# Loop order of the fourth adjacency product in the softmax-aggregation layers, with the tile-stepping helper and the second-weight load adjusted to match

A Trainium2 kernel in raw Bass, reviewed for correctness before it was run.

## The reference

~~~python
import numpy as np
import jax
import jax.numpy as jnp
def _softmax(x, axis=-1):
    return jax.nn.softmax(x, axis=axis)
def _gelu(x):
    return jax.nn.gelu(x, approximate=True)
def _silu(x):
    return jax.nn.silu(x)
def _sigmoid(x):
    return jax.nn.sigmoid(x)
def _layernorm(x, axis=-1, eps=1e-05):
    m = jnp.mean(x, axis=axis, keepdims=True)
    v = jnp.var(x, axis=axis, keepdims=True)
    return (x - m) / jnp.sqrt(v + eps)
def _scatter_add(tgt, idx, src, axis=0):
    return tgt.at[idx].add(src)
def _segment_sum(src, seg, n):
    return jax.ops.segment_sum(src, seg, n)
kernel_name = 'mk_gnn_resnorm_d4_gnn_r32_0ad430'
def setup_inputs(seed: int=0):
    np.random.seed(seed)
    _w = jnp.asarray
    def _rec_inputs():
        import jax
        import jax.numpy as jnp
        _gk = jax.random.key(seed)
        x = -0.0003713 + 1 * jax.random.normal(jax.random.fold_in(_gk, 1), (3125, 128), jnp.float32)
        _s = jax.random.randint(jax.random.fold_in(_gk, 2), (25000,), 0, 3125, jnp.int32)
        _d = jax.random.randint(jax.random.fold_in(_gk, 3), (25000,), 0, 3125, jnp.int32)
        _loop = jnp.arange(3125, dtype=jnp.int32)
        src = jnp.concatenate([_s, _d, _loop])
        dst = jnp.concatenate([_d, _s, _loop])
        _o = jnp.argsort(dst, stable=True)
        src = src[_o]
        dst = dst[_o]
        edge_attr_20 = jax.random.uniform(jax.random.fold_in(_gk, 12), (53125, 20), jnp.float32, 0.0, 1)
        edge_attr_64 = -9.77346e-05 + 0.999888 * jax.random.normal(jax.random.fold_in(_gk, 13), (53125, 64), jnp.float32)
        edge_weight = jax.random.uniform(jax.random.fold_in(_gk, 15), (53125,), jnp.float32, 0.0, 0.999998)
        return (x, src, dst, edge_attr_20, edge_attr_64, edge_weight)
    x, src, dst, edge_attr_20, edge_attr_64, edge_weight = _rec_inputs()
    def _L0_gnn_setup():
        import jax, jax.numpy as jnp
        import numpy as np
        N_NODES = 3125
        N_EDGES = 50000
        D = 128
        L = 4
        H = 32
        BN_EPS = 1e-05
        def _bn(x, g, b):
            m = jnp.mean(x, axis=0)
            v = jnp.var(x, axis=0)
            return g * (x - m) * jax.lax.rsqrt(v + BN_EPS) + b
        key = jax.random.key(seed)
        ks = jax.random.split(key, 8)
        X = jax.random.normal(ks[0], (N_NODES, D), dtype=jnp.float32)
        edge_index = jax.random.randint(ks[1], (2, N_EDGES), 0, N_NODES, dtype=jnp.int64)
        eps = jax.random.normal(ks[2], (L,), dtype=jnp.float32)
        W1 = jax.random.normal(ks[3], (L, H, D), dtype=jnp.float32) * 0.1
        W2 = jax.random.normal(ks[4], (L, H, H), dtype=jnp.float32) * 0.1
        W3 = jax.random.normal(ks[5], (L, D, H), dtype=jnp.float32) * 0.1
        return {'X': X, 'edge_index': edge_index, 'eps': eps, 'W1': W1, 'b1': jnp.zeros((L, H), jnp.float32), 'g1': jnp.ones((L, H), jnp.float32), 'bt1': jnp.zeros((L, H), jnp.float32), 'W2': W2, 'b2': jnp.zeros((L, H), jnp.float32), 'g2': jnp.ones((L, H), jnp.float32), 'bt2': jnp.zeros((L, H), jnp.float32), 'W3': W3, 'b3': jnp.zeros((L, D), jnp.float32)}
    _L0_gnn_all = _L0_gnn_setup()
    _L0_gnn_in = {k: v for k, v in _L0_gnn_all.items() if k in ('eps', 'W1', 'b1', 'g1', 'bt1', 'W2', 'b2', 'g2', 'bt2', 'W3', 'b3')}
    del _L0_gnn_all
    def _L1_gnn_setup():
        import jax, jax.numpy as jnp
        import numpy as np
        N_NODES = 50000
        N_EDGES = 25000
        D_NODE = 128
        D_EDGE = 64
        D_HID = 128
        D_OUT = 128
        def _linear_params(key, fan_in, fan_out):
            k1, k2 = jax.random.split(key)
            bound = 1.0 / np.sqrt(fan_in)
            W = jax.random.uniform(k1, (fan_out, fan_in), jnp.float32, -bound, bound)
            b = jax.random.uniform(k2, (fan_out,), jnp.float32, -bound, bound)
            return (W, b)
        key = jax.random.key(seed)
        ks = jax.random.split(key, 8)
        node_features = jax.random.normal(ks[0], (N_NODES, D_NODE), jnp.float32)
        edge_features = jax.random.normal(ks[1], (N_EDGES, D_EDGE), jnp.float32)
        edge_index = jax.random.randint(ks[2], (2, N_EDGES), 0, N_NODES, jnp.int64)
        W1, b1 = _linear_params(ks[3], 2 * D_NODE + D_EDGE, D_HID)
        W2, b2 = _linear_params(ks[4], D_HID, D_HID)
        U1, c1 = _linear_params(ks[5], D_NODE + D_HID, D_HID)
        U2, c2 = _linear_params(ks[6], D_HID, D_OUT)
        return {'node_features': node_features, 'edge_features': edge_features, 'edge_index': edge_index, 'W1': W1, 'b1': b1, 'W2': W2, 'b2': b2, 'U1': U1, 'c1': c1, 'U2': U2, 'c2': c2}
    _L1_gnn_all = _L1_gnn_setup()
    _L1_gnn_in = {k: v for k, v in _L1_gnn_all.items() if k in ('W1', 'b1', 'W2', 'b2', 'U1', 'c1', 'U2', 'c2')}
    del _L1_gnn_all
    def _L2_gnn_setup():
        import jax, jax.numpy as jnp
        import numpy as np
        N, E, H = (50000, 25000, 128)
        N_AGGR, HID2 = (3, 256)
        EPS_MSG, EPS_BN, EPS_SM = (1e-07, 1e-05, 1e-16)
        def _segment_softmax(logits, seg, num_segments):
            m = jax.ops.segment_max(logits, seg, num_segments=num_segments)
            m = jnp.where(jnp.isfinite(m), m, 0.0)
            e = jnp.exp(logits - m[seg])
            s = jax.ops.segment_sum(e, seg, num_segments=num_segments)
            return e / (s[seg] + EPS_SM)
        def _genconv(x, src, dst, W1, W2, gamma, beta, t):
            n = x.shape[0]
            msg = jax.nn.relu(x[src]) + EPS_MSG
            w = _segment_softmax(msg * t, dst, n)
            aggr = jax.ops.segment_sum(msg * w, dst, num_segments=n)
            h = x + aggr
            h = h @ W1
            mu = h.mean(axis=0)
            var = h.var(axis=0)
            h = (h - mu) * jax.lax.rsqrt(var + EPS_BN) * gamma + beta
            h = jax.nn.relu(h)
            return h @ W2
        key = jax.random.key(seed)
        ks = jax.random.split(key, 6)
        x_hat = jax.random.normal(ks[0], (N, H), jnp.float32)
        edge_index = jax.random.randint(ks[1], (2, E), 0, N)
        W1 = jax.random.normal(ks[2], (N_AGGR, H, HID2), jnp.float32) / np.sqrt(H).astype(np.float32)
        W2 = jax.random.normal(ks[3], (N_AGGR, HID2, H), jnp.float32) / np.sqrt(HID2).astype(np.float32)
        gamma = jnp.ones((N_AGGR, HID2), jnp.float32)
        beta = jnp.zeros((N_AGGR, HID2), jnp.float32)
        t = jnp.ones((N_AGGR,), jnp.float32)
        return {'x_hat': x_hat, 'edge_index': edge_index, 'W1': W1, 'W2': W2, 'gamma': gamma, 'beta': beta, 't': t}
    _L2_gnn_all = _L2_gnn_setup()
    _L2_gnn_in = {k: v for k, v in _L2_gnn_all.items() if k in ('W1', 'W2', 'gamma', 'beta', 't')}
    del _L2_gnn_all
    def _L3_gnn_setup():
        import jax, jax.numpy as jnp
        import numpy as np
        import math
        LOG2 = math.log(2.0)
        def shifted_softplus(x):
            return jax.nn.softplus(x) - LOG2
        key = jax.random.key(seed)
        ks = jax.random.split(key, 12)
        n_atoms, n_pairs = (1250, 20000)
        d_basis, d_filt, n_rbf = (128, 128, 20)
        x = jax.random.normal(ks[0], (n_atoms, d_basis), dtype=jnp.float32)
        f_ij = jax.random.uniform(ks[1], (n_pairs, n_rbf), dtype=jnp.float32)
        idx_i = jax.random.randint(ks[2], (n_pairs,), 0, n_atoms)
        idx_j = jax.random.randint(ks[3], (n_pairs,), 0, n_atoms)
        rcut_ij = jax.random.uniform(ks[4], (n_pairs,), dtype=jnp.float32)
        s_in = 1.0 / math.sqrt(d_basis)
        s_f = 1.0 / math.sqrt(n_rbf)
        s_out = 1.0 / math.sqrt(d_filt)
        W_in = jax.random.uniform(ks[5], (d_filt, d_basis), minval=-s_in, maxval=s_in)
        b_in = jax.random.uniform(ks[6], (d_filt,), minval=-s_in, maxval=s_in)
        W_f = jax.random.uniform(ks[7], (d_filt, n_rbf), minval=-s_f, maxval=s_f)
        b_f = jax.random.uniform(ks[8], (d_filt,), minval=-s_f, maxval=s_f)
        W_out = jax.random.uniform(ks[9], (d_basis, d_filt), minval=-s_out, maxval=s_out)
        b_out = jax.random.uniform(ks[10], (d_basis,), minval=-s_out, maxval=s_out)
        return {'x': x, 'f_ij': f_ij, 'idx_i': idx_i, 'idx_j': idx_j, 'rcut_ij': rcut_ij, 'W_in': W_in, 'b_in': b_in, 'W_f': W_f, 'b_f': b_f, 'W_out': W_out, 'b_out': b_out}
    _L3_gnn_all = _L3_gnn_setup()
    _L3_gnn_in = {k: v for k, v in _L3_gnn_all.items() if k in ('W_in', 'b_in', 'W_f', 'b_f', 'W_out', 'b_out')}
    del _L3_gnn_all
    return {'x': x, 'src': src, 'dst': dst, 'edge_attr_20': edge_attr_20, 'edge_attr_64': edge_attr_64, 'edge_weight': edge_weight, 'L0_gnn_eps': _L0_gnn_in['eps'], 'L0_gnn_W1': _L0_gnn_in['W1'], 'L0_gnn_b1': _L0_gnn_in['b1'], 'L0_gnn_g1': _L0_gnn_in['g1'], 'L0_gnn_bt1': _L0_gnn_in['bt1'], 'L0_gnn_W2': _L0_gnn_in['W2'], 'L0_gnn_b2': _L0_gnn_in['b2'], 'L0_gnn_g2': _L0_gnn_in['g2'], 'L0_gnn_bt2': _L0_gnn_in['bt2'], 'L0_gnn_W3': _L0_gnn_in['W3'], 'L0_gnn_b3': _L0_gnn_in['b3'], 'L1_gnn_W1': _L1_gnn_in['W1'], 'L1_gnn_b1': _L1_gnn_in['b1'], 'L1_gnn_W2': _L1_gnn_in['W2'], 'L1_gnn_b2': _L1_gnn_in['b2'], 'L1_gnn_U1': _L1_gnn_in['U1'], 'L1_gnn_c1': _L1_gnn_in['c1'], 'L1_gnn_U2': _L1_gnn_in['U2'], 'L1_gnn_c2': _L1_gnn_in['c2'], 'L2_gnn_W1': _L2_gnn_in['W1'], 'L2_gnn_W2': _L2_gnn_in['W2'], 'L2_gnn_gamma': _L2_gnn_in['gamma'], 'L2_gnn_beta': _L2_gnn_in['beta'], 'L2_gnn_t': _L2_gnn_in['t'], 'L3_gnn_W_in': _L3_gnn_in['W_in'], 'L3_gnn_b_in': _L3_gnn_in['b_in'], 'L3_gnn_W_f': _L3_gnn_in['W_f'], 'L3_gnn_b_f': _L3_gnn_in['b_f'], 'L3_gnn_W_out': _L3_gnn_in['W_out'], 'L3_gnn_b_out': _L3_gnn_in['b_out']}
def reference(x, src, dst, edge_attr_20, edge_attr_64, edge_weight, L0_gnn_eps, L0_gnn_W1, L0_gnn_b1, L0_gnn_g1, L0_gnn_bt1, L0_gnn_W2, L0_gnn_b2, L0_gnn_g2, L0_gnn_bt2, L0_gnn_W3, L0_gnn_b3, L1_gnn_W1, L1_gnn_b1, L1_gnn_W2, L1_gnn_b2, L1_gnn_U1, L1_gnn_c1, L1_gnn_U2, L1_gnn_c2, L2_gnn_W1, L2_gnn_W2, L2_gnn_gamma, L2_gnn_beta, L2_gnn_t, L3_gnn_W_in, L3_gnn_b_in, L3_gnn_W_f, L3_gnn_b_f, L3_gnn_W_out, L3_gnn_b_out):
    import jax
    import jax.numpy as jnp
    def _L0_gnn_ref(X, edge_index, eps, W1, b1, g1, bt1, W2, b2, g2, bt2, W3, b3):
        import jax, jax.numpy as jnp
        import numpy as np
        N_NODES = 3125
        N_EDGES = 50000
        D = 128
        L = 4
        H = 32
        BN_EPS = 1e-05
        def _bn(x, g, b):
            m = jnp.mean(x, axis=0)
            v = jnp.var(x, axis=0)
            return g * (x - m) * jax.lax.rsqrt(v + BN_EPS) + b
        src, dst = (edge_index[0], edge_index[1])
        for l in range(L):
            S = jax.ops.segment_sum(X[src], dst, num_segments=N_NODES)
            Z = (1.0 + eps[l]) * X + S
            h = jax.nn.relu(_bn(Z @ W1[l].T + b1[l], g1[l], bt1[l]))
            h = jax.nn.relu(_bn(h @ W2[l].T + b2[l], g2[l], bt2[l]))
            X = h @ W3[l].T + b3[l]
        return X
    def _L1_gnn_ref(node_features, edge_features, edge_index, W1, b1, W2, b2, U1, c1, U2, c2):
        import jax, jax.numpy as jnp
        import numpy as np
        N_NODES = 50000
        N_EDGES = 25000
        D_NODE = 128
        D_EDGE = 64
        D_HID = 128
        D_OUT = 128
        def _linear_params(key, fan_in, fan_out):
            k1, k2 = jax.random.split(key)
            bound = 1.0 / np.sqrt(fan_in)
            W = jax.random.uniform(k1, (fan_out, fan_in), jnp.float32, -bound, bound)
            b = jax.random.uniform(k2, (fan_out,), jnp.float32, -bound, bound)
            return (W, b)
        row, col = (edge_index[0], edge_index[1])
        msg_in = jnp.concatenate([node_features[row], node_features[col], edge_features], axis=1)
        h = jax.nn.relu(msg_in @ W1.T + b1)
        messages = h @ W2.T + b2
        agg = jax.ops.segment_sum(messages, col, num_segments=node_features.shape[0])
        upd_in = jnp.concatenate([node_features, agg], axis=1)
        g = jax.nn.relu(upd_in @ U1.T + c1)
        return g @ U2.T + c2
    def _L2_gnn_ref(x_hat, edge_index, W1, W2, gamma, beta, t):
        import jax, jax.numpy as jnp
        import numpy as np
        N, E, H = (50000, 25000, 128)
        N_AGGR, HID2 = (3, 256)
        EPS_MSG, EPS_BN, EPS_SM = (1e-07, 1e-05, 1e-16)
        def _segment_softmax(logits, seg, num_segments):
            m = jax.ops.segment_max(logits, seg, num_segments=num_segments)
            m = jnp.where(jnp.isfinite(m), m, 0.0)
            e = jnp.exp(logits - m[seg])
            s = jax.ops.segment_sum(e, seg, num_segments=num_segments)
            return e / (s[seg] + EPS_SM)
        def _genconv(x, src, dst, W1, W2, gamma, beta, t):
            n = x.shape[0]
            msg = jax.nn.relu(x[src]) + EPS_MSG
            w = _segment_softmax(msg * t, dst, n)
            aggr = jax.ops.segment_sum(msg * w, dst, num_segments=n)
            h = x + aggr
            h = h @ W1
            mu = h.mean(axis=0)
            var = h.var(axis=0)
            h = (h - mu) * jax.lax.rsqrt(var + EPS_BN) * gamma + beta
            h = jax.nn.relu(h)
            return h @ W2
        src, dst = (edge_index[0], edge_index[1])
        h = x_hat
        for l in range(N_AGGR):
            h = _genconv(h, src, dst, W1[l], W2[l], gamma[l], beta[l], t[l])
            h = jax.nn.relu(h)
        return h
    def _L3_gnn_ref(x, f_ij, idx_i, idx_j, rcut_ij, W_in, b_in, W_f, b_f, W_out, b_out):
        import jax, jax.numpy as jnp
        import numpy as np
        import math
        LOG2 = math.log(2.0)
        def shifted_softplus(x):
            return jax.nn.softplus(x) - LOG2
        n_atoms = x.shape[0]
        h = x @ W_in.T + b_in
        Wij = shifted_softplus(f_ij @ W_f.T + b_f) * rcut_ij[:, None]
        x_ij = h[idx_j] * Wij
        agg = jax.ops.segment_sum(x_ij, idx_i, num_segments=n_atoms)
        return shifted_softplus(agg @ W_out.T + b_out)
    edge_index = jnp.stack([src, dst])
    x = _layernorm(x + _L0_gnn_ref(x, edge_index, L0_gnn_eps, L0_gnn_W1, L0_gnn_b1, L0_gnn_g1, L0_gnn_bt1, L0_gnn_W2, L0_gnn_b2, L0_gnn_g2, L0_gnn_bt2, L0_gnn_W3, L0_gnn_b3), axis=-1)
    x = _layernorm(x + _L1_gnn_ref(x, edge_attr_64, edge_index, L1_gnn_W1, L1_gnn_b1, L1_gnn_W2, L1_gnn_b2, L1_gnn_U1, L1_gnn_c1, L1_gnn_U2, L1_gnn_c2), axis=-1)
    x = _layernorm(x + _L2_gnn_ref(x, edge_index, L2_gnn_W1, L2_gnn_W2, L2_gnn_gamma, L2_gnn_beta, L2_gnn_t), axis=-1)
    x = _layernorm(x + _L3_gnn_ref(x, edge_attr_20, src, dst, edge_weight, L3_gnn_W_in, L3_gnn_b_in, L3_gnn_W_f, L3_gnn_b_f, L3_gnn_W_out, L3_gnn_b_out), axis=-1)
    return x
_drawn_inputs = setup_inputs
def setup_inputs(seed=0):
    import zlib
    import numpy as np
    out = dict(_drawn_inputs(seed))
    spreads = {'L0_gnn_b1': (0.0, 0.8),
     'L0_gnn_g1': (1.0, 0.2),
     'L0_gnn_bt1': (0.0, 0.1),
     'L0_gnn_b2': (0.0, 0.8),
     'L0_gnn_g2': (1.0, 0.2),
     'L0_gnn_bt2': (0.0, 0.1),
     'L0_gnn_b3': (0.0, 0.1),
     'L2_gnn_gamma': (1.0, 0.2),
     'L2_gnn_beta': (0.0, 0.1),
     'L2_gnn_t': (1.0, 0.2)}
    factors = {'L1_gnn_c1': 4.05}
    for name, (base, spread) in spreads.items():
        noise = np.random.default_rng([zlib.crc32(name.encode()), seed]).standard_normal(out[name].shape)
        drawn = base * np.exp(spread * noise) if base else spread * noise
        out[name] = jnp.asarray(drawn.astype(out[name].dtype))
    for name, factor in factors.items():
        out[name] = (out[name] * factor).astype(out[name].dtype)
    return out
~~~

## The kernel before

This version passed the check below.

Parts that the change does not touch are left out, as marked.

~~~python
import numpy as np
import concourse.bass as bass
import concourse.mybir as mybir
from contextlib import ExitStack
F32, BF16, F16 = mybir.dt.float32, mybir.dt.bfloat16, mybir.dt.float16
I32, I16 = mybir.dt.int32, mybir.dt.int16
ALU = mybir.AluOpType
ACT = mybir.ActivationFunctionType
AX = mybir.AxisListType
N = 3125
E = 53125
D = 128
P = 125
NT = N // P
NC = E // P
CR = 85
CJ = NC // CR
WN = 20
NW = (N + WN - 1) // WN
F = 4
WG = 4
NG = (NW + WG - 1) // WG
WCOLS = NT * WN
WBASE = 512
NKEY = NW
SC = 4
KEPT = 9500
PW = 450
PIECES = [(j, j * PW, min(PW, N - j * PW)) for j in range((N + PW - 1) // PW)]
NP = len(PIECES)
ACT_P = [0, 2, 4]
DVE_P = [1, 3, 5, 6]
GL, GH = 4, 32
FE, FR = 64, 20
ROW = 24
ONE_C, RCUT_C, DST_C, SRC_C = 20, 21, 22, 23
AL, AH = 3, 256
EPS_MSG = 1e-7
EPS_BN = 1e-5
EPS_LN = 1e-5
BAND = 4.0
REACH = 11.0
LARGE = 32768.0
SPLIT = 2048.0
GRID = 768.0
RINGS, APART = 6, 4
HEAD, TAIL = [0, 0, 6, 6], [6, 4, 6, 6]
MARKS = [10, 11, 12, 13, 14, 15, 16]
GIN_TURNS = 22
LOG2 = float(np.log(2.0))
EW, PAIR = 128, 2
PAIRS = -(-E // (PAIR * EW))
TP = PAIRS // 2
MW = 64
MT = -(-N // MW)
VISITS = PAIRS + MT - 1
KB, RING, LAG = 3, 4, 2
EDGE_VISITS, SLOTS, DEPTH = PAIRS + NT - 1, 8, 4
assert PAIRS == 2 * TP and VISITS == 256 and EDGE_VISITS % 8 == 0 and N - (MT - 1) * MW < MW
RW = 6
class Steps:
    def __init__(self, eng, sem, base=0, apart=False):
        self.eng, self.sem, self.base, self.n, self.apart = eng, sem, base, 0, apart
    def __call__(self, ins):
        self.n += 1
        ins.then_inc(self.sem, 1)
        self.eng.wait_ge(self.sem, self.base + self.n)
        if self.apart:
            self.eng.nop(nofuse=True)
class Words:
    def __init__(self, region, at=0, end=None):
        self.region, self.at, self.end = region, at, end or region.shape[1]
    def __call__(self, rows, cols, dt=F32):
        words = cols if dt in (F32, I32) else (cols + 1) // 2
        ap = self.region[:, self.at:self.at + words]
        self.at += words
        assert self.at <= self.end, (self.at, self.end)
        return (ap if dt == F32 else ap.bitcast(dt))[0:rows, 0:cols]
def build(nc, a, out):
    ctx = ExitStack()
    with ctx, nc.allow_non_contiguous_dma(reason="small columns"):
        used, held = {}, []
        def sem(name):
            used[name] = used.get(name, 0) + 1
            held.append(nc.alloc_semaphore(f"{name}_{used[name]}"))
            return held[-1]
        def phase(body, *args, **options):
            body(G, *args, **options)
            nc.clear_and_free_semaphores(held)
            held.clear()
            nc.all_engine_barrier()
        adj_all = ctx.enter_context(nc.sbuf_tensor("adj", [128, NT * N + WN - 5], F16))
        adj = adj_all[0:P, 0:NT * N].rearrange("p (s n) -> p s n", n=N)
        work = ctx.enter_context(nc.sbuf_tensor("work", [128, 4 * N], F32))
        extra = ctx.enter_context(nc.sbuf_tensor("extra", [128, 2048], F32))
        small = ctx.enter_context(nc.sbuf_tensor("small", [128, 1256], F32))
        ranges = ctx.enter_context(nc.sbuf_tensor("ranges", [1, RW], I32))
        ident = ctx.enter_context(nc.sbuf_tensor("ident", [128, 128], F32))
        pay = ctx.enter_context(nc.sbuf_tensor("pay", [P, 2 * SC * ROW], F32))
        ps = ctx.enter_context(nc.psum_tensor("ps", [128, 8, 512], F32))
        T = [work[:, k * N:(k + 1) * N] for k in range(4)]
        p_rows = nc.dram_tensor("p_rows", (N, D), F32, kind="Internal").ap()
        h_rows = nc.dram_tensor("h_rows", (N, D), F32, kind="Internal").ap()
        edge_rows = nc.dram_tensor("edge_rows", (PAIR * PAIRS * EW, ROW), F32, kind="Internal").ap()
        deg_row = nc.dram_tensor("deg_row", (1, N), F32, kind="Internal").ap()
        places = nc.dram_tensor("places", (P, NC), I32, kind="Internal").ap()
        over_d = nc.dram_tensor("over_d", (NC,), I32, kind="Internal").ap()
        x_kept = nc.dram_tensor("x_kept", (D, N), F32, kind="Internal").ap()
        G = dict(nc=nc, a=a, out=out, sem=sem, adj=adj, adj_all=adj_all[0:P, :], over_d=over_d, adj_words=adj_all[:, :].bitcast(F32), work=work, small=small, extra=extra,
                 ranges=ranges, ident=ident, ps=ps, T=T, p_rows=p_rows, h_rows=h_rows, edge_rows=edge_rows,
                 deg_row=deg_row, x_kept=x_kept, pay=pay, places=places)
        index = Words(work, KEPT)
        keep = dict(key_v=index(P, F * NW), low_v=index(P, F * NW), key_c=index(P, NC + 1), low_c=index(P, NC + 1),
                    over_n=index(1, 1, I32), over=index(1, NC, I32), place_i=index(P, NC, I32))
        phase(prepare, keep)
        phase(adjacency, keep)
        phase(gin)
# ... lines 118 to 128 left out
MAGIC = 12582912.0
def prepare(G, keep):
# ... lines 131 to 134 left out
    ROWS = CJ * P
# ... lines 136 to 145 left out
    SLOTS = CJ + F - 1
# ... lines 147 to 153 left out
    NB = NT + NT % 2
# ... lines 155 to 163 left out
    MOVES = [(4 + h, h) for h in range(2)]
    HALF = F * NW // 2
    with nc.Block() as block:
        @block.sync
        def _(eng):
# ... lines 169 to 175 left out
        def _(eng):
# ... lines 177 to 197 left out
            eng.partition_all_reduce(keym, keys, CR, bass.bass_isa.ReduceOp.max).then_inc(s_keym, 1)
            with eng.Fori(0, NB // 2) as i:
                for k in range(2):
                    h = i * 2 + k
# ... lines 202 to 206 left out
        def _(eng):
# ... lines 208 to 210 left out
            eng.activation(low_c[:, 0:NC].rearrange("p (r j) -> p r j", j=CJ),
                           ps[0:P, 1, 0:NC].rearrange("p (j r) -> p r j", j=CJ), ACT.Copy).then_inc(s_out, 1)
            with eng.Fori(0, NB // 2) as i:
                for k in range(2):
                    eng.wait_ge(s_rank, i * 2 + k + 1)
                    eng.activation(earlier[k][:, 0:NC], ps[0:P, 2 * k, 0:NC], ACT.Copy).then_inc(s_early, 1)
        @block.tensor
        def _(eng):
# ... lines 219 to 235 left out
            for _ in range(2):
                eng.nop(nofuse=True).then_inc(s_placed, 1)
            with eng.Fori(0, NB // 2) as i:
                for k in range(2):
                    eng.wait_ge(s_hot, i * 2 + k + 1)
# ... lines 241 to 243 left out
        def _(eng):
# ... lines 245 to 333 left out
            scan(0, 0)
            with eng.Fori(1, NB // 2) as i:
                hots(0, i * 2)
                scan(1, nc.s_assert_within(i * 2 - 1, 1, NB - 1))
# ... lines 338 to 344 left out
def adjacency(G, keep):
# ... lines 346 to 360 left out
    BY_ACT = [0, 2]
    GA, GD = len(BY_ACT), WG * F - len(BY_ACT)
# ... lines 363 to 370 left out
    GV = WG * F
    def groups(eng, body):
        with eng.Fori(0, (NG - 2) // 2) as i:
            body(i * 2, 0, WG)
            body(i * 2 + 1, 1, WG)
        body(NG - 2, 0, WG)
        body(NG - 1, 1, NW - (NG - 1) * WG)
    def listed(eng):
        return nc.s_assert_within(eng.value_load(over_n[0:1, 0:1], min_val=1, max_val=NC), 1, NC)
    with nc.Block() as block:
        @block.sync
        def _(eng):
# ... lines 383 to 395 left out
        def _(eng):
# ... lines 397 to 399 left out
            eng.wait_ge(s_const, 4)
            def body(g, parity, n):
                for k in range(n):
                    if k % 2 == 0:
# ... lines 404 to 409 left out
                    for v in range(F):
# ... lines 411 to 413 left out
                        eng.tensor_scalar(ring[k][v], code, key_v[:, at], None, ALU.is_equal).then_inc(s_code, 1)
            groups(eng, body)
            eng.wait_ge(s_kept, NW + 2 * WG)
            eng.wait_ge(s_over, 16)
            count = listed(eng)
            with eng.Fori(0, count) as i:
                word = eng.value_load(over[0:1, bass.ds(i, 1)], min_val=0, max_val=(NC << 8) + NW - 1)
                c, w = nc.s_assert_within(word >> 8, 0, NC), nc.s_assert_within(word & 255, 0, NW - 1)
# ... lines 422 to 434 left out
        def _(eng):
# ... lines 436 to 444 left out
            for k in BY_ACT:
                near(0, k)
            def body(g, parity, n):
                for k in range(n):
                    eng.wait_ge(s_used, g * GV + k * F + F + GV)
# ... lines 450 to 454 left out
                    eng.activation(out, ps[0:P, parity * WG + k, 0:WCOLS].rearrange("p (s c) -> p s c", c=WN)[:, :, 0:cols],
                                   ACT.Copy).then_inc(s_kept, 1)
            groups(eng, body)
        @block.tensor
        def _(eng):
            for _ in range(GV):
                eng.nop(nofuse=True).then_inc(s_used, 1)
            def body(g, parity, n):
                for k in range(n):
                    eng.wait_ge(s_kept, g * WG + k + 1)
                    for v in range(F):
# ... lines 466 to 470 left out
                        eng.matmul(ps[0:P, parity * WG + k, 0:WCOLS], lows[k][:, v, :], ring[k][v],
                                   start=v == 0, stop=v == F - 1).then_inc(s_used, 1)
            groups(eng, body)
            eng.wait_ge(s_x, 1)
            count = listed(eng)
            with eng.Fori(0, count) as i:
                eng.wait_ge(s_x, i + 1)
                eng.matmul(ps[0:P, 0, 0:WCOLS], low_x, code_x, start=True, stop=True).then_inc(s_sum, 1)
def gin(G):
    nc, a, sem, small, ident, ps, adj, T = (G[k] for k in ("nc", "a", "sem", "small", "ident", "ps", "adj", "T"))
    GROUPS = range(D // GH)
    COUNTS = [NT // 4 + (g < NT % 4) for g in GROUPS]
    FIRST = [sum(COUNTS[:g]) for g in GROUPS]
    FULL = min(COUNTS)
    LONG, SHORT = COUNTS[0] * P, FULL * P
    assert COUNTS == [FULL + 1] + [FULL] * 3
    HALF = (LONG + 1) // 2
    SIDES = [(7, 0, HALF), (0, HALF, LONG)]
    RELUS = [(D, 0, HALF), (D, HALF, SHORT), (GH, SHORT, LONG)]
    NR = len(RELUS)
    WIDE = D + 3 * GH
    pay, places, edge_rows = G["pay"], G["places"], G["edge_rows"]
    pay3 = pay[:, :].rearrange("p (k f) -> p k f", f=ROW)
    SETS = range(2)
# ... lines 495 to 505 left out
    YW = 3 * GH + 2
# ... lines 507 to 519 left out
    X, S = T[1], T[2]
    JOIN, ROWS, OWN = (ps[:, 7, 0:(GL - 1) * GH], ps[0:3 * GH + 1, 7, 128:128 + (GL - 1) * GH],
                       ps[:, 7, 256:256 + GL - 1])
    MEAN, VAR = ps[:, 2, 0:1], ps[:, 2, 1:2]
# ... lines 524 to 540 left out
    s_x = sem("x_product_ready")
    with nc.Block() as block:
        @block.sync
        def _(eng):
# ... lines 545 to 558 left out
            for b in SETS:
                fill(0, b)
            with eng.Fori(1, GIN_TURNS) as q:
                for b in SETS:
                    fill(q, b)
# ... lines 564 to 566 left out
        def _(eng):
# ... lines 568 to 570 left out
            eng.memset(parts[:, :, 3 * GH:YW], 1.0).then_inc(s_ones, 1)
            with eng.Fori(0, GIN_TURNS) as q:
                for b in SETS:
                    eng.wait_ge(s_pay[b], q * 32 + 32)
# ... lines 575 to 684 left out
        def _(eng):
# ... lines 686 to 701 left out
            for l in range(GL):
# ... lines 703 to 730 left out
                four(0, True)
                with eng.Fori(1, FULL) as i:
                    four(i, False)
                for j, c0, cw in PIECES:
# ... lines 735 to 784 left out
def layernorm(G, save_degree=False, early=None):
# ... lines 786 to 795 left out
    assert s_.at <= PAIR * PAIRS
    with nc.Block() as block:
        @block.sync
        def _(eng):
# ... lines 800 to 849 left out
def edge_mlp(G, first):
# ... lines 851 to 855 left out
    NGR, NQ = len(groups), len(quads)
# ... lines 857 to 862 left out
    QW_AT, R_AT = 4 * N - MT * MW - MT * D, 4 * N - MT * MW
# ... lines 864 to 866 left out
    R = work[:, R_AT:4 * N]
    stage = {g: work[0:P, R_AT + 512 * g:R_AT + 512 * g + len(t) * D] for g, t in groups[1:]}
    stage[NGR - 1] = pay[0:P, 0:D]
    HELD = 8
# ... lines 871 to 884 left out
    PROD = [ps[0:EW, b, 0:PAIR * D] for b in range(2)]
    SUM = [ps[:, 4 + b, 0:MW] for b in range(2)]
    PASSED = ps[0:EW, 3, 0:VISITS]
# ... lines 888 to 905 left out
    FOLD, FOLD_B = ps[:, 7, 0:D], ps[0:1, 7, D:2 * D]
# ... lines 907 to 912 left out
    READ = VISITS - 4
# ... lines 914 to 919 left out
    WITHIN = "both parts of a visit's word are bounded by the way the table is made"
# ... lines 921 to 927 left out
    def rows_out(eng, n):
        g, tiles = groups[n]
        eng.wait_ge(s_p, n + 1)
        eng.dma_start(p_rows.rearrange("(s p) c -> p s c", p=P)[:, tiles[0]:tiles[-1] + 1, :],
                      stage[g].rearrange("p (s c) -> p s c", c=D)).then_inc(s_prow, 16)
    with nc.Block() as block:
        @block.sync
        def _(eng):
# ... lines 936 to 1194 left out
def genconv(G):
# ... lines 1196 to 1198 left out
    x, den = T[1], T[3]
    h1 = [T[2], T[3]]
    w2 = G["extra"][:, 0:2 * D].rearrange("p (k c) -> p k c", k=2)
    s_, x_, o_ = Words(small), Words(G["extra"]), Words(T[0])
    high_e = o_(P, 24 * D, F16)
    acc = o_(D, N, BF16)
    low_e = x_(P, 24 * D, F16)
    low_e_last, high_e_last = x_(P, D, F16), x_(P, D, F16)
    apart = x_(P, APART * D, F16)
    msg, msg_last = T[2][0:P, 0:(NT - 1) * D], x_(P, D)
    e = [s_(P, D) for _ in range(RINGS)]
    w1 = s_(D, AH)
    vec = s_(D, 4)
    t_all = s_(D, AL)
    logits, ext, lim, top, spread = (s_(D, n) for n in (2, 2, 3, 3, 1))
    minus_t, widest, narrow = s_(D, AL), s_(D, 1), s_(D, 1)
    shift_s = top[:, 0:1]
    before_f, steps_f, later = s_(1, 1), s_(1, 1), s_(D, 1)
    stats, mv, sd, scale, shift, tmp, epsc = (s_(D, n) for n in (12 * NP, 2, 1, 2, 2, 1, 1))
    greatest, eps_m = s_(D, NP), s_(D, 1)
    place = s_(P, 2 * SC, I32)
    spare = s_(PAIR * PAIRS * EW - E, ROW)
    pay3 = pay[:, :].rearrange("p (k f) -> p k f", f=ROW)
    SETS = range(2)
    TURNS = NC // (2 * SC)
    EACH = (TURNS - GIN_TURNS) // AL
    groups = [(g, range(4 * g, min(NT, 4 * g + 4))) for g in range((NT + 3) // 4)]
    NGR = len(groups)
    FROM = NT - APART
    ORDER = [(0, s) for s in range(NT)] + [(1, s) for s in range(FROM, NT)] + [(1, s) for s in range(FROM)]
    TILES = len(ORDER)
    assert TAIL[1] == APART and NGR <= NP and NT == 25 and groups[-1][1] == range(NT - 1, NT)
    X_ACT, X_DVE = [0, 2, 4, 6], [1, 3, 5]
    R_ACT, R_DVE = [0, 2, 4, 6], [1, 3, 5]
    M_ACT, M_DVE = [3, 4, 5, 6], [0, 1, 2]
    s_saved, s_t, s_w1, s_w2 = sem("x_saved"), sem("t_loaded"), sem("w1_loaded"), sem("w2_loaded")
    s_v, s_spread, s_top, s_band = sem("vector_step"), sem("spread_ready"), sem("spread_reduced"), sem("bands_ready")
    s_before, s_eps = sem("band_count_ready"), sem("message_floor_ready")
    s_y, s_e, s_w, s_hi, s_rest, s_lo = (sem(n) for n in ("exponent_ready", "exp_ready", "weighted_ready", "high_ready",
                                                          "rest_ready", "low_ready"))
    s_ma, s_mv = sem("messages_by_scalar"), sem("messages_by_vector")
    s_tr = sem("nodes_transposed")
    s_used, s_sum, s_read = sem("parts_used"), sem("piece_summed"), sem("piece_taken")
    s_shift, s_inv, s_weight, s_num = (sem(n) for n in ("shift_ready", "den_inverted", "weight_ready", "sums_weighted"))
    s_mask, s_more = sem("aggregate_marked"), sem("later_band")
    s_h1, s_h1o, s_var, s_sd, s_aff = (sem(n) for n in ("hidden_product", "hidden_read_out", "variance",
                                                        "deviation", "affine"))
    s_ra, s_rs, s_rv = sem("hidden_by_scalar"), sem("hidden_scaled"), sem("hidden_by_vector")
    s_acc, s_copied, s_max, s_scale = (sem(n) for n in ("aggregate_cleared", "x_copied", "piece_greatest",
                                                       "message_scale_ready"))
    s_spare, s_spared = sem("spare_rows_ready"), sem("spare_rows_written")
    s_pay, s_sc = [sem(f"edges_loaded_{b}") for b in "ab"], [sem(f"edges_scattered_{b}") for b in "ab"]
    s_x, s_xa, s_xv, s_back = (sem(n) for n in ("x_product", "x_by_scalar", "x_by_vector", "x_restored"))
    def first_band(eng, l):
        if l == 0:
            return 0
        eng.wait_ge(s_before, l)
        return eng.value_load(ranges[0:1, l * 2 + 1:l * 2 + 2], min_val=0, max_val=1 << 20)
    def band_count(eng, l):
        eng.wait_ge(s_band, l + 1)
        return eng.value_load(ranges[0:1, l * 2:l * 2 + 1], min_val=1, max_val=1 << 20)
    def x_ready(eng, l, j):
        if j in X_ACT:
            eng.wait_ge(s_xa, l * len(X_ACT) + X_ACT.index(j) + 1)
        else:
            eng.wait_ge(s_xv, l * len(X_DVE) + X_DVE.index(j) + 1)
    def steps(eng, first, end, body):
        at = first + (end - first) % 4
        for s in range(first, at):
            body(s)
        with eng.Fori(0, (end - at) // 4) as i:
            for j in range(4):
                body(i * 4 + (at + j))
    def column(s):
        return slice(s * D, (s + 1) * D) if isinstance(s, int) else bass.ds(s * D, D)
    def high_of_exp(s):
        return high_e_last if isinstance(s, int) and s == NT - 1 else high_e[:, column(s)]
    def low_of_exp(s):
        return low_e_last if isinstance(s, int) and s == NT - 1 else low_e[:, column(s)]
    def low_of_sum(s):
        return high_of_exp(s)
    def high_of_sum(s):
        return apart[:, column(s - FROM)] if isinstance(s, int) and s >= FROM else low_of_exp(s)
    def part_of(p, s):
        return (high_of_exp, low_of_exp, low_of_sum, high_of_sum)[p](s)
    def of_node(s):
        return msg[:, s * D:(s + 1) * D] if s < NT - 1 else msg_last
    def of_group(g):
        return msg[:, g * 4 * D:(g + 1) * 4 * D] if g < NGR - 1 else msg_last
    with nc.Block() as block:
        @block.sync
        def _(eng):
            eng.dma_start(t_all, a["agg_t"].rearrange("(o l) -> o l", o=1).to_broadcast([D, AL])).then_inc(s_t, 16)
            eng.dma_start(x_kept[:, :], T[0]).then_inc(s_saved, 16)
            eng.wait_ge(s_spare, 2)
            eng.dma_start(edge_rows.rearrange("(p c) f -> p c f", p=EW)[E % EW:EW, PAIR * PAIRS - 1, :],
                          spare).then_inc(s_spared, 16)
            eng.wait_ge(s_spared, 16)
            def fill(q, b, n=SC):
                if not first_of_all(q):
                    eng.wait_ge(s_sc[b], q * (16 * SC))
                c = (q * 2 + b) * SC + GIN_TURNS * 2 * SC
                eng.dma_start(pay3[:, b * SC:b * SC + n, :], a["edge_pay"][bass.ds(c * P, n * P), :]
                              .rearrange("(k p) f -> p k f", p=P)).then_inc(s_pay[b], 16)
                eng.dma_start(place[:, b * SC:b * SC + n], places[:, bass.ds(c, n)]).then_inc(s_pay[b], 16)
            for b in SETS:
                fill(0, b)
            with eng.Fori(1, TURNS - GIN_TURNS) as q:
                for b in SETS:
                    fill(q, b)
            fill(TURNS - GIN_TURNS, 0, NC - TURNS * 2 * SC)
            eng.wait_ge(s_sc[0], 16 * ((TURNS - GIN_TURNS) * SC + NC - TURNS * 2 * SC))
            eng.wait_ge(s_sc[1], 16 * (TURNS - GIN_TURNS) * SC)
            eng.wait_ge(s_back, 16)
        @block.gpsimd
        def _(eng):
            def scatter(q, b, n=SC):
                eng.wait_ge(s_pay[b], q * 32 + 32)
                eng.nop(nofuse=True)
                for k in range(b * SC, b * SC + n):
                    eng.indirect_dma_start(edge_rows[:, :], bass.IndirectOffsetOnAxis(ap=place[:, k:k + 1], axis=0),
                                           pay[:, k * ROW:(k + 1) * ROW], None).then_inc(s_sc[b], 16)
            for l in range(AL):
                eng.wait_ge(s_spread, l + 1)
                eng.partition_all_reduce(top, lim, D, bass.bass_isa.ReduceOp.max).then_inc(s_top, 1)
                if l == 0:
                    eng.wait_ge(s_copied, 1)
                    eng.wait_ge(s_saved, 16)
                    eng.wait_ge(s_max, NP)
                    eng.wait_ge(s_tr, NGR)
                else:
                    eng.wait_ge(s_x, l * NP)
                eng.memset(acc, 0.0).then_inc(s_acc, 1)
                with eng.Fori(0, EACH) as i:
                    for b in SETS:
                        scatter(i + l * EACH, b)
            for q in range(AL * EACH, TURNS - GIN_TURNS):
                for b in SETS:
                    scatter(q, b)
            scatter(TURNS - GIN_TURNS, 0, NC - TURNS * 2 * SC)
        @block.vector
        def _(eng):
            step = Steps(eng, s_v)
# ... lines 1342 to 1352 left out
            for l in range(AL):
# ... lines 1354 to 1383 left out
                eng.wait_ge(s_scale, l + 1)
                with eng.Fori(0, count) as b:
                    r = b + before
                    def weighted(n):
# ... lines 1388 to 1410 left out
                    def mark(j):
# ... lines 1412 to 1414 left out
                        eng.scalar_tensor_tensor(acc[:, c0:c0 + cw], den[:, c0:c0 + cw], later[:, 0:1],
                                                 acc[:, c0:c0 + cw], ALU.mult, ALU.max).then_inc(s_mask, 1)
                    def produce(n, end):
                        if n + 2 < end:
                            weighted(n + 2)
                        rest(n)
                        if n + 1 < end:
                            high(n + 1)
                    def sum_of(p, j):
                        eng.wait_ge(s_sum, r * (4 * NP) + (p * NP + j + 2))
                        return ps[:, j, 0:PIECES[j][2]], den[:, PIECES[j][1]:PIECES[j][1] + PIECES[j][2]]
                    def add_to_x(p, j, scale):
# ... lines 1427 to 1432 left out
                        eng.scalar_tensor_tensor(x[:, c0:c0 + cw], y, widest[:, 0:1], x[:, c0:c0 + cw],
                                                 ALU.mult, ALU.add).then_inc(s_read, 1)
                    weighted(0)
                    weighted(1)
# ... lines 1437 to 1445 left out
                    for j, c0, cw in PIECES:
                        y, w = sum_of(0, j)
                        eng.scalar_tensor_tensor(w, y, 1e-30, acc[:, c0:c0 + cw], ALU.max, ALU.add).then_inc(s_read, 1)
                    for n in range(NT, TILES):
                        produce(n, TILES)
                    eng.wait_ge(s_read, r * (4 * NP) + 2 * NP)
                    for j, c0, cw in PIECES:
                        y, w = sum_of(1, j)
                        eng.scalar_tensor_tensor(w, y, 1.0 / SPLIT, w, ALU.mult, ALU.add).then_inc(s_read, 1)
                    eng.wait_ge(s_read, r * (4 * NP) + 3 * NP)
                    def accepted(j):
                        w = den[:, PIECES[j][1]:PIECES[j][1] + PIECES[j][2]]
# ... lines 1458 to 1505 left out
                if l + 1 < AL:
                    step(eng.tensor_copy(steps_f, ranges[0:1, l * 2:l * 2 + 1]))
                    step(eng.tensor_tensor(before_f, before_f, steps_f, ALU.add))
                    eng.tensor_copy(ranges[0:1, l * 2 + 3:l * 2 + 4], before_f).then_inc(s_before, 1)
                for j, c0, cw in PIECES:
                    if j in X_DVE:
                        eng.wait_ge(s_x, l * NP + j + 1)
                        eng.tensor_scalar(x[:, c0:c0 + cw], ps[:, j, 0:cw], 0.0, None, ALU.max).then_inc(s_xv, 1)
                    x_ready(eng, l, j)
                    if l + 1 < AL:
                        eng.tensor_reduce(greatest[:, j:j + 1], x[:, c0:c0 + cw], axis=AX.X, op=ALU.max).then_inc(s_max, 1)
        @block.scalar
        def _(eng):
            def relu(l, k, j):
                _, c0, cw = PIECES[j]
                eng.activation(h1[k][:, c0:c0 + cw], h1[k][:, c0:c0 + cw], ACT.Relu,
                               bias=shift[:, k:k + 1], scale=scale[:, k:k + 1]).then_inc(s_ra, 1)
            def load_first(l):
                eng.dma_start(w1, a["agg_w1"][:, l * AH:(l + 1) * AH]).then_inc(s_w1, 16)
                eng.dma_start(vec, a["agg_vec"][:, l * 4:(l + 1) * 4]).then_inc(s_w1, 16)
            eng.preload_act_table_set("exp_and_others")
            eng.activation(x, T[0], ACT.Copy).then_inc(s_copied, 1)
            load_first(0)
            eng.wait_ge(s_eps, 1)
            for l in range(AL):
                if l:
                    for g in M_ACT:
                        eng.wait_ge(s_tr, l * NGR + g + 1)
                        eng.activation(of_group(g), ps[0:P, g, 0:len(groups[g][1]) * D], ACT.Identity,
                                       bias=eps_m[0:P, :]).then_inc(s_ma, 1)
                before = first_band(eng, l)
                count = band_count(eng, l)
                eng.wait_ge(s_mv, len(M_ACT) + (l + 1) * len(M_DVE))
                if l:
                    eng.wait_ge(s_ma, l * len(M_ACT))
                with eng.Fori(0, count) as b:
                    r = b + before
                    def exponent(n):
                        if n == 0:
                            eng.wait_ge(s_lo, r * TILES + 1)
                        if n >= RINGS:
                            eng.wait_ge(s_lo, r * TILES + (n - RINGS + 2))
                        eng.activation(e[n % RINGS], of_node(ORDER[n][1]), ACT.Relu, bias=shift_s[0:P, :],
                                       scale=minus_t[0:P, l:l + 1]).then_inc(s_y, 1)
                    def exponential(n):
                        eng.wait_ge(s_y, r * TILES + (n + 1))
                        eng.activation(e[n % RINGS], e[n % RINGS], ACT.Exp, scale=-1.0).then_inc(s_e, 1)
                    def low(n):
                        q, s = ORDER[n]
                        eng.wait_ge(s_rest, r * TILES + (n + 1))
                        if n == 0:
                            eng.wait_ge(s_sum, r * (4 * NP) + 1)
                        if n == NT:
                            eng.wait_ge(s_sum, r * (4 * NP) + NP + 1)
                        eng.activation(low_of_sum(s) if q else low_of_exp(s), e[n % RINGS], ACT.Copy,
                                       scale=SPLIT).then_inc(s_lo, 1)
                    eng.wait_ge(s_shift, r + 1)
                    for n in range(4):
                        exponent(n)
                    for n in range(3):
                        exponential(n)
                    for n in range(TILES + 1):
                        if n + 4 < TILES:
                            exponent(n + 4)
                        if n + 3 < TILES:
                            exponential(n + 3)
                        if n:
                            low(n - 1)
                eng.preload_act_table_set("sqrt_and_others")
                bands = count + before
                eng.wait_ge(s_read, bands * (4 * NP) + 1)
                eng.dma_start(w2, a["agg_w2"][:, l * 2:l * 2 + 2, :]).then_inc(s_w2, 16)
                def read_out(k, pieces):
                    for j, c0, cw in pieces:
                        eng.wait_ge(s_h1, l * (2 * NP) + k * NP + j + 1)
                        eng.activation(h1[k][:, c0:c0 + cw], ps[:, j, 0:cw], ACT.Copy).then_inc(s_h1o, 1)
                def deviation(k):
                    eng.wait_ge(s_var, l * 2 + k + 1)
                    eng.activation(sd, mv[:, 1:2], ACT.Sqrt, bias=epsc).then_inc(s_sd, 1)
                read_out(0, PIECES)
                if l == AL - 1:
                    eng.dma_start(T[0], x_kept[:, :]).then_inc(s_back, 16)
                read_out(1, PIECES[0:5])
                deviation(0)
                read_out(1, PIECES[5:])
                eng.wait_ge(s_aff, l * 2 + 1)
                for j in range(NP - 1):
                    relu(l, 0, j)
                deviation(1)
                eng.preload_act_table_set("exp_and_others")
                relu(l, 0, NP - 1)
                eng.wait_ge(s_aff, l * 2 + 2)
                for j in R_ACT:
                    relu(l, 1, j)
                for j in X_ACT:
                    _, c0, cw = PIECES[j]
                    eng.wait_ge(s_x, l * NP + j + 1)
                    eng.activation(x[:, c0:c0 + cw], ps[:, j, 0:cw], ACT.Relu).then_inc(s_xa, 1)
                if l + 1 < AL:
                    load_first(l + 1)
        @block.tensor
        def _(eng):
            for s, n in ((s_sum, 1), (s_read, NP), (s_shift, 1), (s_lo, 1)):
                for _ in range(n):
                    eng.nop(nofuse=True).then_inc(s, 1)
            for l in range(AL):
                nodes = x if l else T[0]
                for g, each in groups:
                    if l:
                        for j in range(each[0] * P // PW, ((each[-1] + 1) * P - 1) // PW + 1):
                            x_ready(eng, l - 1, j)
                        x_ready(eng, l - 1, g)
                    for i, s in enumerate(each):
                        ins = eng.transpose(ps[0:P, g, i * D:(i + 1) * D], nodes[:, s * P:(s + 1) * P], ident[:, :])
                    ins.then_inc(s_tr, 1)
                before = first_band(eng, l)
                if l:
                    eng.wait_ge(s_ma, l * len(M_ACT))
                eng.wait_ge(s_mv, (l + 1) * len(M_DVE) + len(M_ACT))
                count = band_count(eng, l)
                with eng.Fori(0, count) as b:
                    r = b + before
                    def ready(p, s):
                        at = s if p < 2 else s + (NT + APART)
                        eng.wait_ge(*((s_hi, r * TILES + (at + 1)) if p in (0, 3) else (s_lo, r * TILES + (at + 2))))
                    def product(p, s, j, last):
                        _, c0, cw = PIECES[j]
                        first = isinstance(s, int) and s == 0
                        if first:
                            eng.wait_ge(s_read, r * (4 * NP) + (p * NP + j + 1))
                        if isinstance(s, int):
                            cols = adj[:, s, c0:c0 + cw]
                        else:
                            cols = adj[:, bass.ds(s, 1), c0:c0 + cw].rearrange("p o c -> p (o c)")
                        ins = eng.matmul(ps[:, j, 0:cw], part_of(p, s), cols, start=first, stop=last,
                                         skip_group_check=True)
                        if last:
                            ins.then_inc(s_sum, 1)
                        return ins
                    for p in range(4):
                        by_piece = NT - TAIL[p]
                        if HEAD[p]:
                            ready(p, HEAD[p] - 1)
                            for j in range(NP):
                                for s in range(HEAD[p]):
                                    product(p, s, j, False)
                        def tile(s):
# ... lines 1653 to 1655 left out
                            if p == 1:
                                ins.then_inc(s_used, 1)
                        steps(eng, HEAD[p], by_piece, tile)
                        ready(p, NT - 1 if p < 2 else FROM - 1)
                        for j in range(NP):
                            for s in range(by_piece, NT):
                                product(p, s, j, s == NT - 1)
                bands = count + before
                for k in range(2):
                    for j, c0, cw in PIECES:
                        if k == 0:
                            eng.wait_ge(s_read, bands * (4 * NP) + (j + 1))
                            if j == 0:
                                eng.wait_ge(s_w1, l * 32 + 32)
# ... lines 1670 to 1706 left out
def interaction(G, store):
# ... lines 1708 to 1717 left out
    NGR = len(groups)
    stage = [free(P, 4 * D) for _ in groups]
    S = free(D, N)
    gathered = free(EW, SLOTS * PAIR * D)
    soft, msg, hot = ([free(EW, PAIR * n) for _ in range(DEPTH)] for n in (D, D, P))
    SIDE = 64
    TALL = SIDE + PAIR * ROW
# ... lines 1725 to 1733 left out
    TR = [ps[0:TALL, b, 0:EW] for b in range(2)]
    PROD = [ps[0:EW, 2 + b, 0:PAIR * D] for b in range(DEPTH)]
    SUM = [ps[:, 6 + b, 0:P] for b in range(2)]
    PASSED = ps[0:EW, 7, 0:EDGE_VISITS]
# ... lines 1738 to 1753 left out
    A_MAX = 40.0
# ... lines 1755 to 1760 left out
    WITHIN = "both parts of a visit's word are bounded by the way the table is made"
# ... lines 1762 to 1766 left out
    def tile_of(word):
        return nc.s_assert_within(word >> 9, 0, NT - 1, skip_runtime_bounds_check_because=WITHIN)
    with nc.Block() as block:
        @block.sync
        def _(eng):
# ... lines 1772 to 2028 left out
    b_low, e = s_(D, 1), T[1]
    with nc.Block() as block:
        @block.tensor
        def _(eng):
# ... lines 2033 to 2053 left out
def store(G):
    nc, sem, T, out = G["nc"], G["sem"], G["T"], G["out"]
    s_out = sem("stored")
    with nc.Block() as block:
        @block.sync
        def _(eng):
            eng.dma_start(out[:, :], T[0]).then_inc(s_out, 16)
            eng.wait_ge(s_out, 16)
def layout(inputs):
# ... lines 2063 to 2071 left out
    r = dict(x=i["x"].T, src=i["src"], dst=i["dst"], src_cols=cols(i["src"]), dst_cols=cols(i["dst"]),
# ... lines 2073 to 2075 left out
             gin_w1r=np.concatenate([np.tile(v.T, (1, 4)) for v in i["L0_gnn_W1"][1:]], axis=1),
             gin_w3t=np.concatenate([np.tile(v, (1, 4)) for v in i["L0_gnn_W3"][:-1]], axis=1))
# ... lines 2078 to 2082 left out
    for n in ("b1", "g1", "bt1", "b2", "g2", "bt2"):
        r["gin_" + n] = np.tile(i["L0_gnn_" + n].T, (4, 1))
# ... lines 2085 to 2095 left out
def kernel(**inputs):
    import concourse.bacc as bacc
    from concourse.bass_utils import run_bass_kernel_spmd as run
    nc = bacc.Bacc("TRN2", target_bir_lowering=False, num_devices=1, dynamic_dma_scratch_size=8192)
    arrays = layout(inputs)
    aps = {k: nc.dram_tensor(k, v.shape, mybir.dt.from_np(v.dtype), kind="ExternalInput").ap()
           for k, v in arrays.items()}
    out = nc.dram_tensor("out", (D, N), F32, kind="ExternalOutput").ap()
# ... lines 2104 to 2107 left out
~~~

## The change

In each band, the fourth pass of adjacency products (the high parts of the weighted sums) now goes piece by piece over all 25 node tiles. Before, it went tile by tile with a head and a tail by piece. Each 450-column piece therefore finishes early, and the vector engine can fold it into `x` while the tensor engine works on the next piece. The stepping helper skips its hardware loop when no tiles remain for it, and the load of `w2`, which shares storage with operands of that pass, waits until every piece has been read.

~~~diff
--- before.py
+++ after.py
@@ -43,9 +43,9 @@
 LARGE = 32768.0
 SPLIT = 2048.0
 GRID = 768.0
 RINGS, APART = 6, 4
-HEAD, TAIL = [0, 0, 6, 6], [6, 4, 6, 6]
+HEAD, TAIL = [0, 0, 6, 0], [6, 4, 6, 25]
 MARKS = [10, 11, 12, 13, 14, 15, 16]
 GIN_TURNS = 22
 LOG2 = float(np.log(2.0))
 EW, PAIR = 128, 2
@@ -1265,11 +1265,12 @@
     def steps(eng, first, end, body):
         at = first + (end - first) % 4
         for s in range(first, at):
             body(s)
-        with eng.Fori(0, (end - at) // 4) as i:
-            for j in range(4):
-                body(i * 4 + (at + j))
+        if end > at:
+            with eng.Fori(0, (end - at) // 4) as i:
+                for j in range(4):
+                    body(i * 4 + (at + j))
     def column(s):
         return slice(s * D, (s + 1) * D) if isinstance(s, int) else bass.ds(s * D, D)
     def high_of_exp(s):
         return high_e_last if isinstance(s, int) and s == NT - 1 else high_e[:, column(s)]
@@ -1572,9 +1573,9 @@
                         if n:
                             low(n - 1)
                 eng.preload_act_table_set("sqrt_and_others")
                 bands = count + before
-                eng.wait_ge(s_read, bands * (4 * NP) + 1)
+                eng.wait_ge(s_read, bands * (4 * NP) + NP)
                 eng.dma_start(w2, a["agg_w2"][:, l * 2:l * 2 + 2, :]).then_inc(s_w2, 16)
                 def read_out(k, pieces):
                     for j, c0, cw in pieces:
                         eng.wait_ge(s_h1, l * (2 * NP) + k * NP + j + 1)
~~~

## The check

The check is the build for the chip, then a run in the instruction-level simulator with its race detector on. The run must end, and the outputs must be finite and agree with the reference within bounds. The ways it can end:

A. it passes
B. a data race: two accesses to the same memory (SBUF, PSUM or DRAM) that nothing orders, a PSUM bank conflict among them
C. a semaphore race: a wait that different increments can meet, or an increment or clear that is not ordered with a wait and can change what the wait sees
D. deadlock or hang: instructions wait on each other for ever, whether the build finds the cycle, the simulator stops, or the run times out
E. NaN or inf turns up in an output or on the way
F. wrong values: finite, but they differ from the reference by more than the check allows
G. a read of memory that was never written or still holds another tile's data, or an access out of bounds
H. the build refuses the kernel: no space, an operand or instruction that the hardware rules do not allow, or a check of the builder such as low-precision accumulation
I. the chip stops the program with an error

## The review, before the run

**New trip structure.** For `p == 3`, `by_piece = NT - TAIL[3] = 0` and `HEAD[3] = 0`, so the head is skipped. `steps(eng, 0, 0, tile)` gives `at = 0`, and `if end > at` avoids a zero-trip `Fori`. The tail then runs `s` from 0 to 24 for each `j`. That is 175 static products, and each (s, j) pair occurs once. Passes 0, 1 and 2 leave 16, 20 and 12 tiles for the loop, as before.

**Accumulation.** `first` is true for the int `s == 0` of each piece and `last` for `s == 24`. Each bank gets one `start` and one `stop`. The order of `s` within a piece is 0..24 as before, so the sums do not change. One group is open per bank.

**Operands ready.** The single `ready(3, FROM - 1)` gives `at = 20 + 29 = 49`, so it waits for `s_hi >= r*50 + 50`. All 50 high parts are then written, including the four in `apart` at positions 25..28. `high_of_sum` sends s >= 21 to `apart` and the rest to `low_e`, all with static slices. The vector engine produces all of these before it reads pass 1, so this stronger wait cannot close a cycle.

**PSUM banks.** Piece j opens after `s_read >= r*28 + 21 + j + 1`. With 7 initial increments, this means pass 2's piece j has been read. The vector engine reads bank j of pass 3 only after `s_sum >= r*28 + 21 + j + 2`. With 1 initial increment, this is the `last` product of that piece. Meanwhile the tensor engine writes another bank.

**Counts.** Pass 3 still gives 7 `s_sum` increments, so a band totals 28. `s_used` is incremented only for `p == 1`, which is untouched (21 tiles, `TAIL[1] == APART`).

**Same-engine update of `x`.** The pass-3 update of piece j follows the pass-2 update through `s_read`, the `s == 0` wait, the matmuls and `s_sum`. This chain is now per piece, and `x` is touched per piece.

**Reuse by the next band.** Scalar's `low(0)` overwrites `low_e` after `s_sum >= r*28 + 1`, which is the final piece of the previous band's pass 3. `high_e` is read by passes 0 and 2, not by pass 3. The vector engine has already waited for every pass-3 sum before it starts the next band. `apart` is covered in the same way.

**Least trusted place: `w2`.** It occupies `extra[:, 0:256]`, which is tiles 0..3 of `low_e`, and pass 3 reads those. In the old order, one finished piece implied that tiles 0..18 were done for all pieces, so `+ 1` was enough. In the new order, piece 6 still needs tiles 0..3 after piece 0 has been read, so `+ 1` would race. The new wait is `bands * (4 * NP) + NP`, which is 7 initial plus 28 per band. It is met only when the last piece of the last band has been read, and that follows its last matmul. Every `low_e` reader is ordered before the DMA.

**Deadlock from the later wait.** The last pass-3 reads need only tensor products and high parts that already exist. Scalar has finished all its `low` calls by then. Tensor's k = 0 products wait for `s_read` at `j + 1`, and only later products need scalar's read-out. No cycle is visible.

**Other overlaps.** `h1[0]` (over `msg`) is written after `s_h1`, and `h1[1]` (over `den`) after the k = 1 products. Those products follow the k = 0 wait for piece 6. The restore of `T[0]` comes after `read_out(0, PIECES)`. None of these relied on the tile-first order.

**What remains.** Some vector code is not shown and could depend on `HEAD`, `TAIL` or the old pace of pass 3. The in-order vector queue makes that unlikely.

Chances: A 91, B 4, C 1, D 2, E 0.5, F 0.5, G 0.5, H 0.5, I 0.

Forecast: A

## The result

The version passed the check. It also gave the right result on a Trainium2 chip.

## An earlier try

An earlier version of this change failed with a data race:

~~~text
RaceCondition: Single-core race (core 0)
WRITE(extra) without proper synchronization with prior op READ(extra) which is PE instruction #3404, but this WRITE is only synchronized with PE instructions through #3378. The current op is SDMA packets on HWDGE queue of Activation (qActDynamicHW) engines 0,1,2,3,4,5,6,7,8,9,10,11,12,13,14,15 (#7 on engine 0).
Prior Instruction I-35178 :  PE Matmult wait:S[piece_taken_1]>=R[PE_tmp_35175] out=[dt.float32@ps_set+1024:[[4096, 128], [1, 450]]] in=[dt.float16@adj_set+900:[[78140, 125], [1, 450]], dt.float16@extra_set:[[4096, 125], [1, 128]]] start_tensor_calc=True stop_tensor_calc=False tile_size=(128, 128) tile_position=(0, 0) 
Current Instruction I-32941 : ACT DMACopy wait:S[piece_taken_1]>=R[Activation_tmp_32938] out=[dt.float32@extra_set:[[2048, 128], [1, 256]]] in=[dt.float32@agg_w2_set:[[768, 128], [1, 256]]] queue=qActDynamicHW mode=Copy oob_is_err=True cce_op=AluOpType.bypass single_packet=False ant_dge_precooked=True  update:S[w2_loaded_1]+=16
~~~

From that version to this one:

~~~diff
--- before.py
+++ after.py
@@ -1568,19 +1568,19 @@
                     for n in range(TILES + 1):
                         if n + 4 < TILES:
                             exponent(n + 4)
                         if n + 3 < TILES:
                             exponential(n + 3)
                         if n:
                             low(n - 1)
                 eng.preload_act_table_set("sqrt_and_others")
                 bands = count + before
-                eng.wait_ge(s_read, bands * (4 * NP) + 1)
+                eng.wait_ge(s_read, bands * (4 * NP) + NP)
                 eng.dma_start(w2, a["agg_w2"][:, l * 2:l * 2 + 2, :]).then_inc(s_w2, 16)
                 def read_out(k, pieces):
                     for j, c0, cw in pieces:
                         eng.wait_ge(s_h1, l * (2 * NP) + k * NP + j + 1)
                         eng.activation(h1[k][:, c0:c0 + cw], ps[:, j, 0:cw], ACT.Copy).then_inc(s_h1o, 1)
                 def deviation(k):
                     eng.wait_ge(s_var, l * 2 + k + 1)
                     eng.activation(sd, mv[:, 1:2], ACT.Sqrt, bias=epsc).then_inc(s_sd, 1)
                 read_out(0, PIECES)
~~~

## Which parts matter

Each of these was run through the same check:

- the change without its part at lines 47 to 47 (from `HEAD, TAIL = [0, 0, 6, 6], [6, 4, 6, 6]`) of the kernel before: passed the check
- the change without its part at lines 1269 to 1271 (from `with eng.Fori(0, (end - at) // 4) as i:`) of the kernel before: was refused by the build ("AssertionError: Invalid bounds: 0, -1 /   line 88, in phase: body(G, *args, **options) /   line 1606, in genconv: @block.tensor")
- the change without its part at lines 1576 to 1576 (from `eng.wait_ge(s_read, bands * (4 * NP) + 1)`) of the kernel before: failed with a data race ("RaceCondition: Single-core race (core 0) / WRITE(extra) without proper synchronization with prior op READ(extra) which is PE instruction #3404, but this WRITE is only synchronized with PE instructions through #3378. The current op is SDMA packets on HWDGE queue of Activation (qActDynamicHW) engines 0,1,2,3,4,5,6,7,8,9,10,11,12,13,14,15 (#7 on engine 0). / Prior Instruction I-35178 :  PE Matmult wait:S[piece_taken_1]>=R[PE_tmp_35175] out=[dt.float32@ps_set+1024:[[4096, 128], [1, 450]]] in=[dt.float16@adj_set+900:[[78140, 125], [1, 450]], dt.float16@extra_")

## Why

**The riskiest place: `w2` over `low_e`.** `w2` is `G["extra"][:, 0:2 * D]`, which is 256 words. `low_e` starts at the same address with 128 fp16 values (64 words) per tile, so `w2` covers tiles 0 to 3. Pass 3 reads these through `high_of_sum`, which returns `low_of_exp(s)` for `s` below `FROM = 21`.

In the old order, pass 3 ran the head by piece (0..5), the loop by tile (6..18) and the tail by piece (19..24). When piece 0 was finished, tiles 0..18 had been used for every piece. A wait for one read piece therefore cleared tiles 0..3.

In the new order, `HEAD[3] = 0` and `TAIL[3] = 25` make the whole pass run by piece. Tiles 0..3 are read again at the start of each piece, the last time in piece 6.

The wait is now `eng.wait_ge(s_read, bands * (4 * NP) + NP)`. `s_read` starts with 7 increments and gains 28 per band, so the wait is met only when the last piece of the last band has been read. That read waits on `s_sum` from the piece's last product, and the tensor engine runs its matmuls in order. Every reader of tiles 0..3 has then finished.

The small slip was to leave this wait at `+ 1`. Both the earlier try and the run without the part at line 1576 failed with the same race.

The reported matmul has `ps_set+1024` (bank 2), `adj_set+900` (tile 0, column 900, piece 2) and `extra_set` at offset 0, with `start_tensor_calc=True`. It is a product of tile 0 into piece 2. The numbers agree: if #3378 is the last product of piece 0 and the ids between count matmuls alone, the 25 products of piece 1 are #3379 to #3403, and #3404 is the first of piece 2. `+ 1` covered piece 0 alone.

**The empty loop.** `steps(eng, 0, 0, tile)` gives `at = 0` and an empty range. Without `if end > at`, the build stopped with "Invalid bounds: 0, -1". The guard is needed, and it changes nothing for passes 0 to 2, which still have 16, 20 and 12 tiles for the loop.

**Sums and operands.** Each piece still takes `s` from 0 to 24 in order, with `start` at 0 and `stop` at 24. `ready(p, NT - 1 if p < 2 else FROM - 1)` waits for `s_hi >= r * 50 + 50`, all the high parts of the band, before the first product. The `s_read` wait before `s == 0` points the same way, since the vector engine reads pass 2 after its `produce` calls; what a later `ready` would have done was not run.

**PSUM banks.** The vector engine can read bank j while the tensor engine writes another, as it could in the old tail. The Trainium skill, in "PSUM — Partial Sum Buffer", makes simultaneous access by two engines to one bank and quadrant an error, but not access to different banks. The `s_sum` wait holds back the read of bank j. The `s_read` wait before `s == 0` holds back the write.

**The next band.** `low(0)` overwrites `low_e` only after `s_sum >= r * (4 * NP) + 1`. With one initial increment, that already means the final piece of the band before, so this line needed no change.

**What the evidence leaves open.** With the old `HEAD` and `TAIL` the other two parts pass, so the longer wait is harmless there. Whether the new order is faster is not shown. A value between `+ 1` and `+ NP` is not run; with `+ NP - 1`, piece 6 would still be unordered by the same count. Why the report names a product of piece 2 rather than one of piece 1 is not settled.

## On a chip

The result on a Trainium2 chip was right, so the pass held there in the run reported; nothing shown gives its speed or says how many runs were made. What orders the `w2` transfer after the matmuls is the `s_read` wait in the code, not timing. Whether the `+ 1` version would have given wrong numbers on the chip is not shown.

## The review in hindsight

The review was right, and the deciding step was in its least trusted place: "In the new order, piece 6 still needs tiles 0..3 after piece 0 has been read, so `+ 1` would race." It placed `w2` on tiles 0..3 of `low_e` and showed why the old order made one read piece sufficient. It then counted `+ NP` as 7 initial increments plus 28 per band. The earlier try and the run without that part failed at this place, between a matmul reading `extra` and the `w2` transfer.

It also found that the guard avoids a zero-trip `Fori`, but did not say what one would do. The run without the guard shows a refusal by the build.

One weak step is the close: "The in-order vector queue makes that unlikely." An in-order queue alone does not show that lines left out are free of a dependence on the old pace of pass 3. The passing run, not that argument, closes it. The claim that the stronger `s_hi` wait cannot close a cycle rested on visible code, the `produce` loop standing before the reads of pass 1, and was sound.

## What to carry to other kernels

When a loop nest is turned round, list every wait that stands for "this operand is no longer needed" and recount it, because a count that meant "all tiles used" in one order can mean "one piece done" in the other. Look first for storage shared under two names, as with `w2` and `low_e` here, and work out which iteration reads the shared bytes last. When a head or tail takes over the whole range, check that the loop between them is not built with an empty range.
